# A change to a kernel

A Trainium2 kernel in raw Bass. Each change is traced through the code before it is run; then its result is given, and at the end why.

## The inputs

The reference program's inputs, by name, type and shape:

~~~text
L0_attn_x: float32 [2, 1024, 128]
L0_attn_wq: float32 [1024, 128]
L0_attn_wk: float32 [1024, 128]
L0_attn_wv: float32 [1024, 128]
L0_attn_wo: float32 [128, 1024]
L0_ffn_router_w: float32 [128, 8]
L0_ffn_router_b: float32 [8]
L0_ffn_w1: float32 [8, 128, 256]
L0_ffn_b1: float32 [8, 256]
L0_ffn_w2: float32 [8, 256, 128]
L0_ffn_b2: float32 [8, 128]
L1_attn_qkv: float32 [384, 128]
L1_attn_wo: float32 [128, 128]
L1_ffn_fast_b: float32 [16, 16]
L1_ffn_w_fc: float32 [512, 128]
L1_ffn_w_proj: float32 [128, 512]
L1_ffn_u: float32 [512, 16]
L1_ffn_v: float32 [16, 128]
L1_ffn_gate: float32 []
~~~

## The kernel

This version passes the check below. Parts that the changes do not touch are left out, as marked.

~~~python
from contextlib import ExitStack
import numpy as np
import concourse.bass as bass
from concourse import mybir
F32 = mybir.dt.float32
BF16 = mybir.dt.bfloat16
U32 = mybir.dt.uint32
ALU = mybir.AluOpType
ACT = mybir.ActivationFunctionType
AX = mybir.AxisListType
P = 128
B, S, D = 2, 1024, 128
T = B * S
NT = T // P
ST = S // P
BANK = 512
TPB = BANK // P
NB = T // BANK
HEADS = 16
DH0 = 64
HPC = P // DH0
CH0 = HEADS // HPC
DH1 = D // HEADS
HPG = 4
G1 = HEADS // HPG
E, TOPK, F0 = 8, 2, 256
CAP = -(-T * TOPK * 5 // (E * 4))
FC0 = F0 // P
UNITS = FC0 * NB
F1 = 512
FC1 = F1 // P
RANK = 16
NPROB = 3
TBANKS = 3
QUEUED = 4
NMASK = 4
EPS = 1e-5
MASKED = -1e30
F32R = mybir.dt.float32r
PARTS = 3
STACK = PARTS * PARTS * DH1
KIB = 1024
REGION = 148
C_IDENT, C_CAUSAL, C_UPPER, C_IOTA, C_END = 0, 128, 256, 384, 392
def constant_table():
    c = np.zeros((P, C_END), np.float32)
    i = np.arange(P)
    c[:, C_IDENT:C_IDENT + P] = np.eye(P)
    c[:, C_CAUSAL:C_CAUSAL + P] = np.where(i[None, :] > i[:, None], MASKED, 0.0)
    c[:, C_UPPER:C_UPPER + P] = i[:, None] < i[None, :]
    c[:, C_IOTA:C_IOTA + E] = np.arange(E)
    return c
def rotary_table():
    inv = (1.0 / np.float32(10000.0) ** (np.arange(0, DH1, 2, dtype=np.float32) / np.float32(DH1))).astype(np.float32)
    angle = np.arange(S, dtype=np.float32)[None, :] * inv[:, None]
    cos, sin = np.cos(angle), np.sin(angle)
    cos8, sin8 = np.concatenate([cos, cos]), np.concatenate([-sin, sin])
    return np.ascontiguousarray(np.stack([np.tile(cos8, (HEADS, 1)), np.tile(sin8, (HEADS, 1))], 1), np.float32)
class Attention:
    def __init__(self, heads, copies, project):
# ... lines 61 to 64 left out
        self.groups = B * ST
        self.rounds = []
        self.at_step = [[] for _ in range(self.n + 8)]
        self.copied = {"act": 0, "dve": 0}
        self.round_of = {}
        half = self.n // B
# ... lines 71 to 81 left out
        self.n_rounds = len(self.rounds)
    def project(self, step, b, u):
        self.add(step, "P", (b, u // 2, u % 2), ["act"] if u // 2 == 2 else ["act", "dve"])
    def add(self, step, what, args, engines):
        for e in engines:
            self.copied[e] += 1
        self.at_step[step].append(len(self.rounds))
        self.rounds.append((what, args, {e: self.copied[e] for e in engines}))
    def group(self, i):
        return i // self.heads
    def ends_group(self, i):
        return 0 <= i < self.n and self.items[i][2] == self.heads - 1
    def copies_until(self, step):
        last = {}
        for r in range(len(self.rounds)):
            if any(r in self.at_step[x] for x in range(step + 1)):
                last.update(self.rounds[r][2])
        return last
def stage_order(k):
    y = {"y moments": 0, "y norm": 1} if k == 2 else {"y moments": 0, "y norm": 0}
    x = {"x moments": 2, "x norm": 3} if k == 2 else {"x norm": 1, "x moments": 0}
    if k == 0 or k == 4:
        steps = x if k == 0 else {"y moments": 0, "y norm": 1}
    else:
        steps = {**y, **x} if k == 2 else {"y moments": 0, "x norm": 1, "y norm": 0, "x moments": 0}
    return [(what, step - lag) for step in range(NB + 3) for what, lag in steps.items() if 0 <= step - lag < NB]
def build(nc, x, w0, wo0, router_w, router_b, w1, b1, w2, b2, wl1, wo1, fast_bT, w_fc, w_proj, uT, v, gate,
          consts, rotary, out):
    with ExitStack() as ctx:
        def sb(name, shape, dt=F32):
            return ctx.enter_context(nc.sbuf_tensor(name, shape, dt))
        def sem(name):
            return ctx.enter_context(nc.semaphore(name))
        region_at = -(-nc.sbuf_base // 64) * 64
        sb("region", [P, (REGION * KIB + region_at - nc.sbuf_base) // 4 + 8])
        def at(kib, name, shape, dt=F32):
            return nc.alloc_sbuf_tensor_at(name, shape, dt, offset=region_at + kib * KIB)
        attnT = at(0, "attnT", [P, B, CH0, S])
        QTh = at(64, "QTh", [P, B, S], F32R)
        QTl = at(72, "QTl", [P, B, S], F32R)
        Kzh = at(80, "Kzh", [P, B, HPC, S], F32R)
        Kzl = at(96, "Kzl", [P, B, HPC, S], F32R)
        V0 = at(112, "V0", [P, B, ST, P])
        PT0 = at(120, "PT0", [P, 2, HPC, S])
        probs = at(136, "probs", [P, NPROB, S])
        yn = at(136, "yn", [P, 2, TPB, D])
        hT = at(0, "hT", [P, 2, FC0, T])
        acc = at(32, "acc", [P, NT, D])
        wgT = at(40, "wgT", [E, T])
        router = at(48, "router", [P, 8, NT, E])
        lg, ex, top, before, wgt, sel0, sel1, keep = (router[:, n, :, :] for n in range(8))
        idx = at(52, "idx", [P, NT, 8], U32)
        selb = at(53, "selb", [P, NT, E], BF16)
        beforeb = at(54, "beforeb", [P, NT, E], BF16)
        attn1T = at(0, "attn1T", [P, B, G1, S])
        V1 = at(32, "V1", [P, NT, P])
        Zb = at(40, "Zb", [P, NMASK, S], BF16)
        Sm = at(48, "Sm", [P, NMASK, S])
        cs = at(56, "cs", [P, 2, S])
        QS = at(64, "QS", [P, B, HPG, S], BF16)
        KS = at(80, "KS", [P, B, HPG, S], BF16)
        rot = at(96, "rot", [P, 8, S])
        PT1 = at(96, "PT1", [P, 2, HPG, S])
        Vz = at(128, "Vz", [P, B, ST, P])
        parts = at(136, "parts", [P, 2, PARTS, S], BF16)
        relu = at(0, "relu", [P, FC1, T])
        X = sb("X", [P, NT, D])
        xn = sb("xn", [P, NT, D])
        xnT = sb("xnT", [P, T])
        stats = sb("stats", [P, 2, NT, 6])
        mv = sb("mv", [P, 2, NT, 2])
        rstd = sb("rstd", [P, 2, NT])
        power = sb("power", [P, TPB])
        cst = sb("cst", [P, C_END])
        identb = sb("identb", [P, P], BF16)
        causalb = sb("causalb", [P, P], BF16)
        upperb = sb("upperb", [P, P], BF16)
        onesb = sb("onesb", [P, P], BF16)
        onesf = sb("onesf", [1, P])
        ident = cst[:, C_IDENT:C_IDENT + P]
# ... lines 162 to 171 left out
        wcol = sb("wcol", [P, 2, NT])
        w0s = sb("w0s", [P, 3, P])
        wo0s = sb("wo0s", [P, CH0, D])
        rws = sb("rws", [P, E])
        rbs = sb("rbs", [1, E])
# ... lines 177 to 191 left out
        lowA = sb("lowA", [RANK, D])
        w1e = wq_t[:, 0, :]
        w2e = wq_t[:, 1, :].rearrange("p (c d) -> p c d", c=FC1)
        split = nc.dram_tensor("split", (2, PARTS, D, T), BF16, kind="Internal").ap()
        pS = [ctx.enter_context(nc.psum_tensor(f"pS{i}", [P, 2 * BANK], F32)) for i in range(2)]
        pT = [ctx.enter_context(nc.psum_tensor(f"pT{i}", [P, BANK], F32)) for i in range(TBANKS)]
        pO = ctx.enter_context(nc.psum_tensor("pO", [P, BANK], F32))
        bank = [pS[0][:, 0:BANK], pS[0][:, BANK:2 * BANK], pS[1][:, 0:BANK], pS[1][:, BANK:2 * BANK],
                pT[0][:, :], pT[1][:, :], pT[2][:, :], pO[:, :]]
        ld_x, ld_c = sem("ld_x"), sem("ld_c")
        ld_w0, ld_w = sem("ld_w0"), sem("ld_w")
        ld_rot = sem("ld_rot")
        ld_w1 = [sem("ld_w1_0"), sem("ld_w1_1")]
        ld_w2 = [sem("ld_w2_0"), sem("ld_w2_1")]
        const_ready = sem("const_ready")
        zeros_ready = sem("zeros_ready")
        st = [[sem(f"st_{w}{k}") for k in range(5)] for w in "yx"]
        var = [[sem(f"var_{w}{k}") for k in range(5)] for w in "yx"]
        rst = [[sem(f"rstd_{w}{k}") for k in range(5)] for w in "yx"]
        yn_ready = [sem(f"yn_ready{k}") for k in range(5)]
        x_added = [sem(f"x_added{k}") for k in range(5)]
        xn_ready = [sem(f"xn_ready{k}") for k in range(5)]
        tr_done = [sem(f"tr_done{k}") for k in range(5)]
        xnT_ready = [sem(f"xnT_ready{k}") for k in range(5)]
        y_done = [sem(f"y_done{k}") for k in range(5)]
        names = ["s", "mx", "z", "p", "t", "cp_act", "cp_dve", "rd1", "rd", "o", "rs", "n"]
        A = [{n: sem(f"a{k}_{n}") for n in names} for k in range(2)]
        proj1, proj1_copied = sem("proj1"), sem("proj1_copied")
# ... lines 220 to 237 left out
        L = [Attention(HPC, ["act", "dve"], True), Attention(HPG, ["act"], False)]
        first = Attention(HPC, ["act"], False)
        first.rounds, first.at_step, first.copied = [], [[]], {"act": 0, "dve": 0}
        for u in range(6):
            first.project(0, 0, u)
        AHEAD = [{"t": len(first.rounds), **first.copied}, {"t": 0, "act": 0, "dve": 0}]
        block = ctx.enter_context(nc.Block())
        @block.sync
        def _(sp):
# ... lines 247 to 249 left out
            sp.dma_start(cst[:, :], consts).then_inc(ld_c, 16)
            sp.dma_start(w0s[:, :, :], w0[0, :, :, :]).then_inc(ld_w0, 16)
            for dst, src in ((wfc[:, :, :], w_fc.rearrange("(c p) d -> p c d", p=P)), (wpj[:, :], w_proj),
                             (wo0s[:, :, :], wo0.rearrange("(c p) d -> p c d", p=P)),
                             (rws[:, :], router_w), (rbs[:, :], router_b),
                             (b1s[:, :, :], b1), (b2s[:, :], b2),
                             (wl1s[:, :, :], wl1), (wo1s[:, :, :], wo1),
                             (fbs[:, :], fast_bT), (uTs[:, :], uT), (vs[:, :], v),
                             (gates[:, :], gate.to_broadcast([RANK, 1]))):
                sp.dma_start(dst, src).then_inc(ld_w, 16)
            for e in range(2):
                sp.dma_start(w1s[:, e, :], w1[e, :, :]).then_inc(ld_w1[e], 16)
                sp.dma_start(w2s[:, e, :, :], w2[e, :, :].rearrange("(c p) d -> p c d", p=P)).then_inc(ld_w2[e], 16)
            plan = L[0]
            second = max(r for r, (what, args, _) in enumerate(plan.rounds) if what == "P" and args[0] == 1)
            with sp.Fori(0, CH0 - 1) as c:
                sp.wait_ge(A[0]["t"], c * plan.n_rounds + AHEAD[0]["t"] + second + 1)
                sp.dma_start(w0s[:, :, :], w0[bass.ds(c + 1, 1), :, :, :].rearrange("o p k e -> p (o k) e")).then_inc(ld_w0, 16)
            sp.wait_ge(A[0]["t"], (CH0 - 1) * plan.n_rounds + AHEAD[0]["t"] + second + 1)
            sp.dma_start(w0s[:, :, :], w0[0, :, :, :]).then_inc(ld_w0, 16)
            sp.wait_ge(y_done[1], NB)
            sp.dma_start(cs[:, :, :], rotary).then_inc(ld_rot, 16)
            with sp.Fori(0, E // 2 - 1) as t:
                for e in range(2):
                    sp.wait_ge(up_done, (t * 2 + e) * UNITS + UNITS)
                    sp.dma_start(w1s[:, e, :], w1[bass.ds(t * 2 + 2 + e, 1), :, :].rearrange("o p f -> p (o f)")).then_inc(ld_w1[e], 16)
                    sp.wait_ge(down_done, (t * 2 + e) * NB + NB)
                    sp.dma_start(w2s[:, e, :, :], w2[bass.ds(t * 2 + 2 + e, 1), :, :].rearrange("o (c p) d -> p (o c) d", p=P)).then_inc(ld_w2[e], 16)
            def stacks(b, g):
                def heads(w, parts):
                    return split[w, parts, bass.ds(g * (HPG * DH1), HPG * DH1), b * S:(b + 1) * S]\
                        .rearrange("k (h d) s -> k d h s", h=HPG)
                for i in range(PARTS):
                    for j in range(PARTS):
                        row = (i * PARTS + j) * DH1
                        sp.dma_start(QS[row:row + DH1, b, :, :], heads(0, slice(i, i + 1)).rearrange("k d h s -> (k d) h s"))\
                            .then_inc(ld_stack[b], 16)
                        sp.dma_start(KS[row:row + DH1, b, :, :], heads(1, slice(j, j + 1)).rearrange("k d h s -> (k d) h s"))\
                            .then_inc(ld_stack[b], 16)
            for i in range(2):
# ... lines 290 to 307 left out
        def _(pool):
            def powers(k):
                for what, j in stage_order(k):
                    if what == "y moments":
                        power_of(k, 0, j)
                    if what == "y norm":
                        t = slice(j * TPB, (j + 1) * TPB)
                        pool.wait_ge(yn_ready[k], j + 1)
                        pool.tensor_tensor(X[:, t, :], X[:, t, :], yn[:, j % 2, :, :], ALU.add).then_inc(x_added[k], 1)
                    if what == "x moments":
                        power_of(k, 1, j)
            def power_of(k, w, j):
                r = rstd[:, w, j * TPB:(j + 1) * TPB]
                pool.wait_ge(var[w][k], j + 1)
                pool.tensor_tensor(r, r, power[:, :], ALU.pow).then_inc(rst[w][k], 1)
            pool.memset(power[:, :], -0.5).then_inc(zeros_ready, 1)
            for j, counted in enumerate((A[0]["n"], A[1]["n"])):
                pool.memset(credit[:, j:j + 1], 0.0).then_inc(counted, 1)
            pool.wait_ge(zeros_ready, 1)
            powers(0)
            pool.memset(onesb[:, :], 1.0).then_inc(zeros_ready, 1)
            pool.memset(onesf[:, :], 1.0).then_inc(zeros_ready, 1)
            steps = [0]
            def link(i):
                steps[0] += 1
                i.then_inc(q_p, 1)
                pool.wait_ge(q_p, steps[0])
            def ternary(w, n, t0, t1):
                scale, up, down = wsc[:, n:n + 1], half_up[:, n:n + 1], half_down[:, n:n + 1]
                pool.tensor_scalar(t0, w, up, None, ALU.is_gt)
                link(pool.tensor_scalar(t1, w, down, None, ALU.is_lt))
                link(pool.tensor_tensor(t0, t0, t1, ALU.subtract))
                link(pool.tensor_tensor(t0, t0, w, ALU.subtract))
                link(pool.tensor_tensor(t0, t0, w, ALU.add))
                link(pool.tensor_scalar(w, t0, scale, None, ALU.mult))
            pool.wait_ge(q_d, 4)
            for f in range(FC1):
                ternary(wfc[:, f, :], f, wq_t[:, 0, 0:D], wq_t[:, 1, 0:D])
            ternary(wpj[:, :], FC1, wq_t[:, 0, :], wq_t[:, 1, :])
            powers(1)
            pool.wait_ge(y_done[1], NB)
            pool.wait_ge(rst[1][1], NB)
            pool.memset(QS[64:P, :, :, :], 0.0).then_inc(zeros_ready, 1)
            pool.memset(KS[64:P, :, :, :], 0.0).then_inc(zeros_ready, 1)
            pool.wait_ge(zeros_ready, 5)
            powers(2)
            pool.wait_ge(ld_rot, 16)
            for i in range(4):
                pool.wait_ge(proj1_copied, 4 * i + 4)
                pool.tensor_tensor(rot[:, 2 * i + 1, :], rot[:, 2 * i + 1, :], cs[:, 1, :], ALU.mult).then_inc(rope_sin, 1)
            pool.memset(Vz[:, :, :, :], 0.0).then_inc(vz_ready, 1)
            powers(3)
            powers(4)
        @block.scalar
        def _(act):
            def copies_T(k):
                for j in range(NB):
                    act.wait_ge(tr_done[k], j + 1)
                    nc.scalar.copy(xnT[:, j * BANK:(j + 1) * BANK], bank[4 + j]).then_inc(xnT_ready[k], 1)
            def projected(a, args, p):
                b, what, j = args
                cols = slice(j * BANK, (j + 1) * BANK)
                if what == 0:
                    i = nc.scalar.mul(QTh[:, b, cols], p, DH0 ** -0.5)
                elif what == 1:
                    nc.scalar.copy(Kzh[0:DH0, b, 0, cols], p[0:DH0, :])
                    i = nc.scalar.copy(Kzh[DH0:P, b, 1, cols], p[DH0:P, :])
                else:
                    i = nc.scalar.copy(V0[:, b, j * TPB:(j + 1) * TPB, :], p)
                i.then_inc(a["cp_act"], 1)
            def attention(k, it):
                a, plan, ahead = A[k], L[k], AHEAD[k]
                PT = PT0 if k == 0 else PT1
                for i in range(plan.n + 2):
                    for r in plan.at_step[i]:
                        what, args, copies = plan.rounds[r]
                        if "act" not in copies:
                            continue
                        act.wait_ge(a["t"], it * plan.n_rounds + ahead["t"] + r + 1)
                        if what == "P":
                            projected(a, args, pT[r % TBANKS][:, :])
                            continue
                        item, k0, nk = args
                        h, g = plan.items[item][2], plan.group(item)
                        if g >= 2:
                            act.wait_ge(a["o"], it * plan.groups + g - 1)
                        nc.scalar.copy(PT[:, g % 2, h, k0 * P:(k0 + nk) * P], pT[r % TBANKS][:, 0:nk * P])\
                            .then_inc(a["cp_act"], 1)
                    if i < plan.n:
                        b, qt, h = plan.items[i]
                        n, g = (qt + 1) * P, plan.group(i)
                        if i >= NPROB:
                            act.wait_ge(a["t"], it * plan.n_rounds + ahead["t"] + plan.round_of[i - NPROB] + 1)
                        if g >= 4 and h == 0:
                            act.wait_ge(a["rd1"], it * plan.groups + g - 3)
                        act.wait_ge(a["mx"], it * plan.n + i + 1)
                        src, sign = (pS[i % 2], 1.0) if k == 0 else (Sm[:, i % NMASK, :], -1.0)
                        nc.scalar.activation(probs[:, i % NPROB, 0:n], src[:, 0:n], ACT.Exp,
                                             bias=nmax[:, i % 4:i % 4 + 1], scale=sign,
                                             accum_out=den[:, g % 4, h:h + 1]).then_inc(a["p"], 1)
# ... lines 408 to 415 left out
            act.wait_ge(w1e_done, 1)
            nc.scalar.copy(w1e[:, :], bank[5]).then_inc(we_ready, 1)
            act.wait_ge(w2e_done, 1)
            nc.scalar.copy(w2e[:, :, :], bank[6]).then_inc(we_ready, 1)
            copies_T(1)
            act.wait_ge(r_, 2)
            nc.scalar.activation(ex[:, :, :], lg[:, :, :], ACT.Exp).then_inc(ex_ready, 1)
            def gelus(e, buf):
                act.wait_ge(b1_ready, e + 1)
                for u in range(UNITS):
                    f, j = u % FC0, u // FC0
                    act.wait_ge(up_done, e * UNITS + u + 1)
                    nc.scalar.activation(hT[:, buf, f, j * BANK:(j + 1) * BANK], bank[u % 4], ACT.Gelu,
                                         bias=b1e[:, buf, f:f + 1]).then_inc(h_ready, 1)
            gelus(0, 0)
            for j in range(NB):
                act.wait_ge(wgT_done, j + 1)
                nc.scalar.copy(wgT[:, j * BANK:(j + 1) * BANK], bank[4 + j][0:E, :]).then_inc(wgT_ready, 1)
            with act.Fori(0, E // 2 - 1) as t:
                gelus(t * 2 + 1, 1)
# ... lines 436 to 438 left out
            def part(i, j):
                if j == 0 and i >= 2:
                    act.wait_ge(part_stored[i % 2], 16)
                if j == 0:
                    act.wait_ge(rope, 2 * i + 2)
                else:
                    act.wait_ge(part_v, 2 * i + 1)
                nc.scalar.copy(parts[:, i % 2, j, :], rot[:, 2 * i, :]).then_inc(part_a, 1)
            for u in range(20):
                act.wait_ge(proj1, u + 1)
                if u < 16:
                    nc.scalar.copy(rot[:, u // 2, (u % 2) * BANK:(u % 2 + 1) * BANK], bank[u % 8]).then_inc(proj1_copied, 1)
                else:
                    nc.scalar.copy(V1[:, (u - 16) * TPB:(u - 15) * TPB, :], bank[u % 4]).then_inc(proj1_copied, 1)
                if u in (9, 11, 13, 15):
                    part((u - 9) // 4, (u - 9) // 2 % 2)
# ... lines 455 to 465 left out
            for j in range(NB):
                act.wait_ge(tr_done[3], j + 1)
                nc.scalar.copy(xnT[:, j * BANK:(j + 1) * BANK], bank[4 + j % 2]).then_inc(xnT_ready[3], 1)
                for f in range(FC1 + 1):
                    if f < FC1:
# ... lines 471 to 478 left out
        def _(dve):
            def moments(k, w, j, tile):
                for n in range(j * TPB, (j + 1) * TPB):
                    i = nc.vector.bn_stats(stats[:, w, n, :], tile(n))
                i.then_inc(st[w][k], 1)
                dve.wait_ge(st[w][k], 2 * j + 1)
                for n in range(j * TPB, (j + 1) * TPB):
                    i = nc.vector.bn_aggr(mv[:, w, n, :], stats[:, w, n, :])
                i.then_inc(st[w][k], 1)
                dve.wait_ge(st[w][k], 2 * j + 2)
                nc.vector.tensor_scalar_add(rstd[:, w, j * TPB:(j + 1) * TPB], mv[:, w, j * TPB:(j + 1) * TPB, 1], EPS)\
                    .then_inc(var[w][k], 1)
            def norm(k, w, j, tile, to, done):
                dve.wait_ge(rst[w][k], j + 1)
                for n in range(j * TPB, (j + 1) * TPB):
                    i = nc.vector.tensor_scalar(to(n), tile(n), mv[:, w, n, 0:1], rstd[:, w, n:n + 1],
                                                ALU.subtract, ALU.mult)
                i.then_inc(done, 1)
            def norm_stage(k, y, y_ready):
                for what, j in stage_order(k):
                    if what == "y moments":
                        y_ready(j)
                        moments(k, 0, j, y)
                    if what == "y norm":
                        if j >= 2:
                            dve.wait_ge(x_added[k], j - 1)
                        norm(k, 0, j, y, lambda n: yn[:, j % 2, n % TPB, :], yn_ready[k])
                    if what == "x moments":
                        if k > 0:
                            dve.wait_ge(x_added[k], j + 1)
                        else:
                            dve.wait_ge(ld_x, 16 * (j + 1))
                        moments(k, 1, j, lambda n: X[:, n, :])
                    if what == "x norm":
                        norm(k, 1, j, lambda n: X[:, n, :], lambda n: xn[:, n, :], xn_ready[k])
            def y_tile(n):
                return bank[n // TPB][:, (n % TPB) * P:(n % TPB + 1) * P]
            def projected(a, args, p):
                b, what, j = args
                cols = slice(j * BANK, (j + 1) * BANK)
                if what == 0:
                    i = nc.vector.scalar_tensor_tensor(QTl[:, b, cols], p, DH0 ** -0.5, QTh[:, b, cols].bitcast(F32),
                                                       ALU.mult, ALU.subtract)
                else:
                    nc.vector.tensor_tensor(Kzl[0:DH0, b, 0, cols], p[0:DH0, :], Kzh[0:DH0, b, 0, cols].bitcast(F32), ALU.subtract)
                    i = nc.vector.tensor_tensor(Kzl[DH0:P, b, 1, cols], p[DH0:P, :], Kzh[DH0:P, b, 1, cols].bitcast(F32), ALU.subtract)
                i.then_inc(a["cp_dve"], 1)
            def attention(k, it, put):
                a, plan, ahead = A[k], L[k], AHEAD[k]
                PT = PT0 if k == 0 else PT1
                def factors_out(g):
                    dve.wait_ge(a["o"], it * plan.groups + g + 1)
                    nc.vector.tensor_copy(rs[:, g % 2, :], pO[:, P:2 * P]).then_inc(a["rs"], 1)
                def outputs(g):
                    dve.wait_ge(a["rs"], it * plan.groups + g + 1)
                    nc.vector.tensor_tensor(put(*plan.order[g]), pO[:, 0:P], rs[:, g % 2, :], ALU.mult).then_inc(a["n"], 1)
                def reciprocals(g):
                    dve.wait_ge(a["p"], it * plan.n + (g + 1) * plan.heads)
                    nc.vector.reciprocal(rden[:, g % 2, 0:plan.heads], den[:, g % 4, 0:plan.heads]).then_inc(a["rd1"], 1)
                def spread(g):
                    dve.wait_ge(a["rd1"], it * plan.groups + g + 1)
                    if g >= 2:
                        dve.wait_ge(a["o"], it * plan.groups + g - 1)
                    nc.vector.tensor_copy(
                        rdb[:, g % 2, :].rearrange("p (h w) -> p h w", h=plan.heads),
                        rden[:, g % 2, 0:plan.heads].rearrange("p (h o) -> p h o", o=1).to_broadcast([P, plan.heads, P // plan.heads]))\
                        .then_inc(a["rd"], 1)
                def mask(i):
                    n = (plan.items[i][1] + 1) * P
                    dve.wait_ge(a["s"], it * plan.n + i + 1)
                    if i >= NMASK:
                        dve.wait_ge(a["p"], it * plan.n + i - NMASK + 1)
                    nc.vector.tensor_scalar(Zb[:, i % NMASK, 0:n], pS[i % 2][:, 0:n], 0.0, MASKED,
                                            ALU.is_equal, ALU.mult).then_inc(a["z"], 1)
                def maximum(i):
                    n = (plan.items[i][1] + 1) * P
# ... lines 555 to 566 left out
                for i in range(plan.n + QUEUED + 2):
                    finished = plan.ends_group(i - QUEUED - 1)
                    summed = plan.ends_group(i - 2)
                    if finished:
                        factors_out(plan.group(i - QUEUED - 1))
                    if i < plan.n and k == 1:
                        mask(i)
                    if finished:
# ... lines 575 to 581 left out
                    for r in plan.at_step[i]:
                        what, args, copies = plan.rounds[r]
                        if "dve" not in copies:
                            continue
                        if what == "P":
                            dve.wait_ge(a["cp_act"], it * plan.copied["act"] + ahead["act"] + copies["act"])
                            projected(a, args, pT[r % TBANKS][:, :])
                            continue
                        item, k0, nk = args
                        hh, gg = plan.items[item][2], plan.group(item)
                        dve.wait_ge(a["t"], it * plan.n_rounds + ahead["t"] + r + 1)
                        if gg >= 2:
                            dve.wait_ge(a["o"], it * plan.groups + gg - 1)
                        nc.vector.tensor_copy(PT[:, gg % 2, hh, k0 * P:(k0 + nk) * P], pT[r % TBANKS][:, 0:nk * P])\
                            .then_inc(a["cp_dve"], 1)
            for kz in (Kzh, Kzl):
                nc.vector.memzero(kz[DH0:P, :, 0, :])
                i = nc.vector.memzero(kz[0:DH0, :, 1, :])
            dve.wait_ge(ld_c, 16)
            nc.vector.tensor_copy(identb[:, :], ident)
            nc.vector.tensor_copy(causalb[:, :], cst[:, C_CAUSAL:C_CAUSAL + P])
            nc.vector.tensor_copy(upperb[:, :], cst[:, C_UPPER:C_UPPER + P]).then_inc(const_ready, 1)
            norm_stage(0, None, None)
            for r, (what, args, copies) in enumerate(first.rounds):
                if "dve" in copies:
                    dve.wait_ge(A[0]["cp_act"], copies["act"])
                    projected(A[0], args, pT[r % TBANKS][:, :])
            dve.wait_ge(ld_w, 16 * 13)
            nc.vector.tensor_reduce(wsc[:, 0:FC1], wfc[:, :, :], AX.X, ALU.add, apply_absolute_value=True)
            nc.vector.tensor_reduce(wsc[:, FC1:FC1 + 1], wpj[:, :], AX.X, ALU.add, apply_absolute_value=True).then_inc(q_d, 1)
            dve.wait_ge(q_d, 1)
            nc.vector.tensor_scalar(wsc[:, 0:FC1], wsc[:, 0:FC1], 1.0 / D, 1e-5, ALU.mult, ALU.max)
            nc.vector.tensor_scalar(wsc[:, FC1:FC1 + 1], wsc[:, FC1:FC1 + 1], 1.0 / F1, 1e-5, ALU.mult, ALU.max).then_inc(q_d, 1)
            dve.wait_ge(q_d, 2)
            nc.vector.tensor_scalar(half_up[:, :], wsc[:, :], 0.5, None, ALU.mult).then_inc(q_d, 1)
            nc.vector.tensor_scalar(half_down[:, :], wsc[:, :], -0.5, None, ALU.mult).then_inc(q_d, 1)
            with dve.Fori(0, CH0) as c:
                attention(0, c, lambda b, qt: attnT[:, b, bass.ds(c, 1), qt * P:(qt + 1) * P].rearrange("p o q -> p (o q)"))
            def y_ready(k):
                return lambda j: dve.wait_ge(y_done[k], j + 1)
            norm_stage(1, y_tile, y_ready(1))
            nc.vector.tensor_copy(b1e[:, 0, :], b1s[:, 0, :]).then_inc(b1_ready, 1)
            nc.vector.tensor_copy(b1e[:, 1, :], b1s[:, 1, :]).then_inc(b1_ready, 1)
            dve.wait_ge(lg_done, 1)
            logits = bank[4][:, 0:NT * E].rearrange("p (n e) -> p n e", n=NT)
            nc.vector.tensor_reduce(m1[:, :], logits, AX.X, ALU.max).then_inc(r_, 1)
            dve.wait_ge(r_, 1)
            nc.vector.tensor_tensor(lg, logits,
                                    m1[:, :].rearrange("p (n o) -> p n o", o=1).to_broadcast([P, NT, E]),
                                    ALU.subtract).then_inc(r_, 1)
            dve.wait_ge(ex_ready, 1)
            for n in range(NT):
                i = nc.vector.max(top[:, n, :], ex[:, n, :])
# ... lines 635 to 649 left out
            nc.vector.tensor_copy(selb[:, :, :], sel0)
            nc.vector.tensor_tensor(wgt, sel0, ex, ALU.mult)
            nc.vector.memset(before[:, 0, :], 0.0).then_inc(r_, 1)
            for n in range(1, NT):
# ... lines 654 to 661 left out
            nc.vector.tensor_tensor(wgt, wgt, gsum[:, :].rearrange("p (n o) -> p n o", o=1).to_broadcast([P, NT, E]),
                                    ALU.mult).then_inc(r_, 1)
            dve.wait_ge(rank_done, 1)
            nc.vector.tensor_scalar(keep, bank[5][:, 0:NT * E].rearrange("p (n e) -> p n e", n=NT),
                                    float(CAP), None, ALU.is_lt).then_inc(r_, 1)
            dve.wait_ge(r_, 12 + NT)
            nc.vector.tensor_tensor(wgt, wgt, keep, ALU.mult).then_inc(wgt_ready, 1)
            dve.wait_ge(wgt_ready, 1)
            for j in range(NB):
# ... lines 671 to 673 left out
            def weighted_sums(t, more):
# ... lines 675 to 679 left out
                for e in range(2):
# ... lines 681 to 686 left out
                    for n in range(NT):
                        if n % TPB == 0:
                            dve.wait_ge(down_done, (t * 2 + e) * NB + n // TPB + 1)
                        nc.vector.scalar_tensor_tensor(acc[:, n, :], bank[4 + n // TPB][:, (n % TPB) * P:(n % TPB + 1) * P],
                                                       wcol[:, e, n:n + 1], acc[:, n, :], ALU.mult, ALU.add).then_inc(added, 1)
            with dve.Fori(0, E // 2 - 1) as t:
                weighted_sums(t, True)
# ... lines 694 to 696 left out
            def left(i, j):
                to = rot[:, 2 * i, :] if j == 0 else parts[:, i % 2, 2, :]
                dve.wait_ge(part_a, 2 * i + j + 1)
                nc.vector.tensor_tensor(to, rot[:, 2 * i, :], parts[:, i % 2, j, :], ALU.subtract).then_inc(part_v, 1)
            for i in range(5):
                if i < 4:
                    dve.wait_ge(proj1_copied, 4 * i + 2)
                    nc.vector.tensor_tensor(rot[:, 2 * i, :], rot[:, 2 * i, :], cs[:, 0, :], ALU.mult).then_inc(rope, 1)
                if i >= 1:
                    left(i - 1, 0)
# ... lines 707 to 714 left out
            with dve.Fori(0, G1) as g:
                dve.wait_ge(A[1]["n"], g * L[1].groups + 1)
                nc.vector.memset(scratch[:, 0:1], 0.0)
                nc.vector.tensor_copy(
                    Vz[:, :, :, :].rearrange("p b t (h w) -> p (b t) h w", h=HPG)[:, :, :, 0:DH1],
                    V1[:, :, bass.ds(g * (HPG * DH1), HPG * DH1)].rearrange("p t (h w) -> p t h w", h=HPG)).then_inc(vz_ready, 1)
                attention(1, g, lambda b, qt: attn1T[:, b, bass.ds(g, 1), qt * P:(qt + 1) * P].rearrange("p o q -> p (o q)"))
            norm_stage(3, y_tile, y_ready(3))
            norm_stage(4, y_tile, y_ready(4))
        @block.tensor
        def _(pe):
            def transposes(k):
                for n in range(NT):
                    if n % TPB == 0:
                        pe.wait_ge(xn_ready[k], n // TPB + 1)
                    i = nc.tensor.transpose(bank[4 + n // TPB][:, (n % TPB) * P:(n % TPB + 1) * P], xn[:, n, :], ident)
                    if n % TPB == TPB - 1:
                        i.then_inc(tr_done[k], 1)
            def project(args, p):
                b, what, j = args
                if what < 2:
                    return nc.tensor.matmul(p, w0s[:, what, :], xnT[:, b * S + j * BANK:b * S + (j + 1) * BANK],
                                            start=True, stop=True)
                for t in range(TPB):
                    col = b * S + j * BANK + t * P
                    m = nc.tensor.matmul(p[:, t * P:(t + 1) * P], xnT[:, col:col + P], w0s[:, 2, :],
                                         start=True, stop=True)
                return m
            def values(k, it, g, i):
                a, plan, ahead = A[k], L[k], AHEAD[k]
                w = P // plan.heads
                PT, V = (PT0, V0) if k == 0 else (PT1, Vz)
# ... lines 747 to 751 left out
                for e2, done in plan.copies_until(i - QUEUED + 2).items():
                    pe.wait_ge(a["cp_" + e2], it * plan.copied[e2] + ahead[e2] + done)
                for kt in range(qt + 1):
                    for h in range(plan.heads):
# ... lines 756 to 758 left out
                m.then_inc(a["o"], 1)
            def attention(k, it):
                a, plan, ahead = A[k], L[k], AHEAD[k]
                for i in range(plan.n + QUEUED + 1):
                    if i < plan.n:
                        b, qt, h = plan.items[i]
                        q = slice(qt * P, (qt + 1) * P)
                        if k == 0 and i == plan.n // B:
                            for e2, done in plan.copies_until(i - QUEUED + 2).items():
                                pe.wait_ge(a["cp_" + e2], it * plan.copied[e2] + ahead[e2] + done)
                        if i >= 2:
                            pe.wait_ge(a["p"] if k == 0 else a["mx"], it * plan.n + i - 1)
                        if k == 1 and i % (plan.n // B) == 0:
                            pe.wait_ge(ld_stack[b], (it + 1) * (16 * 2 * PARTS * PARTS))
                        for c0 in range(0, qt + 1, TPB):
                            nk = min(TPB, qt + 1 - c0)
                            last = c0 + nk == qt + 1
                            keys = slice(c0 * P, (c0 + nk) * P)
                            if k == 0:
                                pairs = ((QTh[:, b, q], Kzh[:, b, h, keys]), (QTh[:, b, q], Kzl[:, b, h, keys]),
                                         (QTl[:, b, q], Kzh[:, b, h, keys]))
                            else:
                                pairs = ((QS[:, b, h, q], KS[:, b, h, keys]),)
                            for n, (lhs, rhs) in enumerate(pairs):
                                nc.tensor.matmul(pS[i % 2][:, keys], lhs, rhs, start=(n == 0),
                                                 stop=(n == len(pairs) - 1 and not last))
                        nc.tensor.matmul(pS[i % 2][:, q], identb[:, :], causalb[:, :],
                                         start=False, stop=True).then_inc(a["s"], 1)
                    if plan.ends_group(i - QUEUED):
                        values(k, it, plan.group(i - QUEUED), i)
                    if i < plan.n + 2:
                        if i >= 2:
                            pe.wait_ge(a["p"], it * plan.n + i - 1)
                        for r in plan.at_step[i]:
                            what, args, copies = plan.rounds[r]
                            if r >= TBANKS:
                                for e2, c2 in plan.rounds[r - TBANKS][2].items():
                                    pe.wait_ge(a["cp_" + e2], it * plan.copied[e2] + ahead[e2] + c2)
                            if what == "P":
                                if args == (0, 0, 0):
                                    pe.wait_ge(ld_w0, it * 16 + 32)
                                m = project(args, pT[r % TBANKS][:, :])
                            else:
                                item, k0, nk = args
                                for kt in range(nk):
                                    m = nc.tensor.transpose(pT[r % TBANKS][:, kt * P:(kt + 1) * P],
                                                            probs[:, item % NPROB, (k0 + kt) * P:(k0 + kt + 1) * P], ident)
                            m.then_inc(a["t"], 1)
            pe.wait_ge(const_ready, 1)
            transposes(0)
            pe.wait_ge(xnT_ready[0], NB)
            pe.wait_ge(ld_w0, 16)
            for r, (what, args, copies) in enumerate(first.rounds):
                if r >= TBANKS:
                    for e2, c2 in first.rounds[r - TBANKS][2].items():
                        pe.wait_ge(A[0]["cp_" + e2], c2)
                project(args, pT[r % TBANKS][:, :]).then_inc(A[0]["t"], 1)
            with pe.Fori(0, CH0) as c:
                a = A[0]
                pe.wait_ge(a["n"], c * L[0].groups + 1)
                for e2 in ("act", "dve"):
                    pe.wait_ge(a["cp_" + e2], c * L[0].copied[e2] + AHEAD[0][e2])
                attention(0, c)
            pe.wait_ge(A[0]["n"], CH0 * L[0].groups + 1)
            pe.wait_ge(ld_w, 16 * 13)
            for n in range(NT):
# ... lines 825 to 830 left out
            for e2 in ("act", "dve"):
                pe.wait_ge(A[0]["cp_" + e2], CH0 * L[0].copied[e2] + AHEAD[0][e2])
            nc.tensor.matmul(bank[4][0:RANK, 0:D], fbs[:, :], vs[:, :], start=True, stop=True).then_inc(lowA_done, 1)
            pe.wait_ge(q_p, 5 * (FC1 + 1))
# ... lines 835 to 849 left out
            nc.tensor.matmul(bank[4][:, 0:NT * E], onesf[:, :], rbs[:, :].rearrange("o (n e) -> o n e", n=1).to_broadcast([1, NT, E]),
                             start=False, stop=True, skip_group_check=True).then_inc(lg_done, 1)
            def up(e, buf, first=False):
                pe.wait_ge(ld_w1[buf], (e - buf) * 8 + 16)
                for u in range(UNITS):
                    f, j = u % FC0, u // FC0
                    if not first or u >= 4:
                        pe.wait_ge(h_ready, e * UNITS + u - 3)
                    nc.tensor.matmul(bank[u % 4], w1s[:, buf, f * P:(f + 1) * P], xnT[:, j * BANK:(j + 1) * BANK],
                                     start=True, stop=True).then_inc(up_done, 1)
# ... lines 860 to 947 left out
def kernel(L0_attn_x, L0_attn_wq, L0_attn_wk, L0_attn_wv, L0_attn_wo, L0_ffn_router_w, L0_ffn_router_b, L0_ffn_w1,
# ... lines 949 to 953 left out
    w0 = np.stack([np.asarray(w).reshape(CH0, P, D).transpose(0, 2, 1) for w in (L0_attn_wq, L0_attn_wk, L0_attn_wv)], 2)
# ... lines 955 to 969 left out
    args = [nc.dram_tensor(f"in_{n}", a.shape, mybir.dt.from_np(a.dtype), kind="ExternalInput").ap() for n, a in arrays.items()]
    out = nc.dram_tensor("out", (T, D), F32, kind="ExternalOutput").ap()
# ... lines 972 to 975 left out
~~~

## The check

Each version is built for the chip and then run in the instruction-level simulator with its race detector on. The run must end, and the outputs must be finite and agree with the reference within bounds. A version can fail by a data race, a semaphore race, a deadlock, NaN or inf, wrong values, a read of memory that it has not written, or a refusal by the build. The simulator fills memory that was never written with NaN and refuses most reads of bytes that still belong to an earlier tile.

## Change 1, to the kernel above

~~~diff
--- before.py
+++ after.py
@@ -40,7 +40,7 @@
 PARTS = 3
 STACK = PARTS * PARTS * DH1
 KIB = 1024
-REGION = 148
+REGION = 156
 C_IDENT, C_CAUSAL, C_UPPER, C_IOTA, C_END = 0, 128, 256, 384, 392
 def constant_table():
     c = np.zeros((P, C_END), np.float32)
@@ -117,10 +117,10 @@
         def at(kib, name, shape, dt=F32):
             return nc.alloc_sbuf_tensor_at(name, shape, dt, offset=region_at + kib * KIB)
         attnT = at(0, "attnT", [P, B, CH0, S])
-        QTh = at(64, "QTh", [P, B, S], F32R)
-        QTl = at(72, "QTl", [P, B, S], F32R)
-        Kzh = at(80, "Kzh", [P, B, HPC, S], F32R)
-        Kzl = at(96, "Kzl", [P, B, HPC, S], F32R)
+        Qs = at(64, "Qs", [P, B, HPC, S], F32R)
+        Kh = at(80, "Kh", [P, B, HPC, S], F32R)
+        Kl = at(96, "Kl", [P, B, HPC, S], F32R)
+        Ql = at(148, "Ql", [P, B, S], F32R)
         V0 = at(112, "V0", [P, B, ST, P])
         PT0 = at(120, "PT0", [P, 2, HPC, S])
         probs = at(136, "probs", [P, NPROB, S])
@@ -144,9 +144,9 @@
         PT1 = at(96, "PT1", [P, 2, HPG, S])
         Vz = at(128, "Vz", [P, B, ST, P])
         parts = at(136, "parts", [P, 2, PARTS, S], BF16)
+        xn = at(148, "xn", [P, NT, D])
         relu = at(0, "relu", [P, FC1, T])
         X = sb("X", [P, NT, D])
-        xn = sb("xn", [P, NT, D])
         xnT = sb("xnT", [P, T])
         stats = sb("stats", [P, 2, NT, 6])
         mv = sb("mv", [P, 2, NT, 2])
@@ -201,6 +201,7 @@
         ld_x, ld_c = sem("ld_x"), sem("ld_c")
         ld_w0, ld_w = sem("ld_w0"), sem("ld_w")
         ld_rot = sem("ld_rot")
+        ld_half = [sem("ld_half0"), sem("ld_half1")]
         ld_w1 = [sem("ld_w1_0"), sem("ld_w1_1")]
         ld_w2 = [sem("ld_w2_0"), sem("ld_w2_1")]
         const_ready = sem("const_ready")
@@ -262,11 +263,26 @@
                 sp.dma_start(w2s[:, e, :, :], w2[e, :, :].rearrange("(c p) d -> p c d", p=P)).then_inc(ld_w2[e], 16)
             plan = L[0]
             second = max(r for r, (what, args, _) in enumerate(plan.rounds) if what == "P" and args[0] == 1)
+            def halves(rounds, b, it, copied, ahead):
+                def counted(what):
+                    return next(c["dve"] for w, args, c in rounds if w == "P" and args == (b, what, 1))
+                lo, hi = slice(0, DH0), slice(DH0, P)
+                sp.wait_ge(A[0]["cp_dve"], it * copied + ahead + counted(0))
+                sp.dma_start(Qs[hi, b, 0, :].bitcast(F32), Ql[lo, b, :].bitcast(F32)).then_inc(ld_half[b], 16)
+                sp.dma_start(Qs[lo, b, 1, :].bitcast(F32), Ql[hi, b, :].bitcast(F32)).then_inc(ld_half[b], 16)
+                sp.wait_ge(A[0]["cp_dve"], it * copied + ahead + counted(1))
+                for kx in (Kh, Kl):
+                    sp.dma_start(kx[hi, b, 0, :].bitcast(F32), kx[lo, b, 0, :].bitcast(F32)).then_inc(ld_half[b], 16)
+                    sp.dma_start(kx[lo, b, 1, :].bitcast(F32), kx[hi, b, 1, :].bitcast(F32)).then_inc(ld_half[b], 16)
+            def turn(c, weights):
+                halves(plan.rounds, 1, c, plan.copied["dve"], AHEAD[0]["dve"])
+                sp.wait_ge(A[0]["t"], c * plan.n_rounds + AHEAD[0]["t"] + second + 1)
+                sp.dma_start(w0s[:, :, :], weights).then_inc(ld_w0, 16)
+                halves(plan.rounds, 0, c, plan.copied["dve"], AHEAD[0]["dve"])
+            halves(first.rounds, 0, 0, 0, 0)
             with sp.Fori(0, CH0 - 1) as c:
-                sp.wait_ge(A[0]["t"], c * plan.n_rounds + AHEAD[0]["t"] + second + 1)
-                sp.dma_start(w0s[:, :, :], w0[bass.ds(c + 1, 1), :, :, :].rearrange("o p k e -> p (o k) e")).then_inc(ld_w0, 16)
-            sp.wait_ge(A[0]["t"], (CH0 - 1) * plan.n_rounds + AHEAD[0]["t"] + second + 1)
-            sp.dma_start(w0s[:, :, :], w0[0, :, :, :]).then_inc(ld_w0, 16)
+                turn(c, w0[bass.ds(c + 1, 1), :, :, :].rearrange("o p k e -> p (o k) e"))
+            turn(CH0 - 1, w0[0, :, :, :])
             sp.wait_ge(y_done[1], NB)
             sp.dma_start(cs[:, :, :], rotary).then_inc(ld_rot, 16)
             with sp.Fori(0, E // 2 - 1) as t:
@@ -347,6 +363,8 @@
             powers(1)
             pool.wait_ge(y_done[1], NB)
             pool.wait_ge(rst[1][1], NB)
+            pool.wait_ge(ld_half[0], (CH0 + 1) * (16 * 6))
+            pool.wait_ge(ld_half[1], CH0 * (16 * 6))
             pool.memset(QS[64:P, :, :, :], 0.0).then_inc(zeros_ready, 1)
             pool.memset(KS[64:P, :, :, :], 0.0).then_inc(zeros_ready, 1)
             pool.wait_ge(zeros_ready, 5)
@@ -368,10 +386,11 @@
                 b, what, j = args
                 cols = slice(j * BANK, (j + 1) * BANK)
                 if what == 0:
-                    i = nc.scalar.mul(QTh[:, b, cols], p, DH0 ** -0.5)
+                    nc.scalar.mul(Qs[0:DH0, b, 0, cols], p[0:DH0, :], DH0 ** -0.5)
+                    i = nc.scalar.mul(Qs[DH0:P, b, 1, cols], p[DH0:P, :], DH0 ** -0.5)
                 elif what == 1:
-                    nc.scalar.copy(Kzh[0:DH0, b, 0, cols], p[0:DH0, :])
-                    i = nc.scalar.copy(Kzh[DH0:P, b, 1, cols], p[DH0:P, :])
+                    nc.scalar.copy(Kh[0:DH0, b, 0, cols], p[0:DH0, :])
+                    i = nc.scalar.copy(Kh[DH0:P, b, 1, cols], p[DH0:P, :])
                 else:
                     i = nc.scalar.copy(V0[:, b, j * TPB:(j + 1) * TPB, :], p)
                 i.then_inc(a["cp_act"], 1)
@@ -517,11 +536,13 @@
                 b, what, j = args
                 cols = slice(j * BANK, (j + 1) * BANK)
                 if what == 0:
-                    i = nc.vector.scalar_tensor_tensor(QTl[:, b, cols], p, DH0 ** -0.5, QTh[:, b, cols].bitcast(F32),
-                                                       ALU.mult, ALU.subtract)
+                    nc.vector.scalar_tensor_tensor(Ql[0:DH0, b, cols], p[0:DH0, :], DH0 ** -0.5,
+                                                   Qs[0:DH0, b, 0, cols].bitcast(F32), ALU.mult, ALU.subtract)
+                    i = nc.vector.scalar_tensor_tensor(Ql[DH0:P, b, cols], p[DH0:P, :], DH0 ** -0.5,
+                                                       Qs[DH0:P, b, 1, cols].bitcast(F32), ALU.mult, ALU.subtract)
                 else:
-                    nc.vector.tensor_tensor(Kzl[0:DH0, b, 0, cols], p[0:DH0, :], Kzh[0:DH0, b, 0, cols].bitcast(F32), ALU.subtract)
-                    i = nc.vector.tensor_tensor(Kzl[DH0:P, b, 1, cols], p[DH0:P, :], Kzh[DH0:P, b, 1, cols].bitcast(F32), ALU.subtract)
+                    nc.vector.tensor_tensor(Kl[0:DH0, b, 0, cols], p[0:DH0, :], Kh[0:DH0, b, 0, cols].bitcast(F32), ALU.subtract)
+                    i = nc.vector.tensor_tensor(Kl[DH0:P, b, 1, cols], p[DH0:P, :], Kh[DH0:P, b, 1, cols].bitcast(F32), ALU.subtract)
                 i.then_inc(a["cp_dve"], 1)
             def attention(k, it, put):
                 a, plan, ahead = A[k], L[k], AHEAD[k]
@@ -594,9 +615,6 @@
                             dve.wait_ge(a["o"], it * plan.groups + gg - 1)
                         nc.vector.tensor_copy(PT[:, gg % 2, hh, k0 * P:(k0 + nk) * P], pT[r % TBANKS][:, 0:nk * P])\
                             .then_inc(a["cp_dve"], 1)
-            for kz in (Kzh, Kzl):
-                nc.vector.memzero(kz[DH0:P, :, 0, :])
-                i = nc.vector.memzero(kz[0:DH0, :, 1, :])
             dve.wait_ge(ld_c, 16)
             nc.vector.tensor_copy(identb[:, :], ident)
             nc.vector.tensor_copy(causalb[:, :], cst[:, C_CAUSAL:C_CAUSAL + P])
@@ -619,6 +637,8 @@
                 attention(0, c, lambda b, qt: attnT[:, b, bass.ds(c, 1), qt * P:(qt + 1) * P].rearrange("p o q -> p (o q)"))
             def y_ready(k):
                 return lambda j: dve.wait_ge(y_done[k], j + 1)
+            dve.wait_ge(ld_half[0], (CH0 + 1) * (16 * 6))
+            dve.wait_ge(ld_half[1], CH0 * (16 * 6))
             norm_stage(1, y_tile, y_ready(1))
             nc.vector.tensor_copy(b1e[:, 0, :], b1s[:, 0, :]).then_inc(b1_ready, 1)
             nc.vector.tensor_copy(b1e[:, 1, :], b1s[:, 1, :]).then_inc(b1_ready, 1)
@@ -768,6 +788,8 @@
                                 pe.wait_ge(a["cp_" + e2], it * plan.copied[e2] + ahead[e2] + done)
                         if i >= 2:
                             pe.wait_ge(a["p"] if k == 0 else a["mx"], it * plan.n + i - 1)
+                        if k == 0 and i % (plan.n // B) == 0:
+                            pe.wait_ge(ld_half[b], (it + 1) * (16 * 6))
                         if k == 1 and i % (plan.n // B) == 0:
                             pe.wait_ge(ld_stack[b], (it + 1) * (16 * 2 * PARTS * PARTS))
                         for c0 in range(0, qt + 1, TPB):
@@ -775,8 +797,7 @@
                             last = c0 + nk == qt + 1
                             keys = slice(c0 * P, (c0 + nk) * P)
                             if k == 0:
-                                pairs = ((QTh[:, b, q], Kzh[:, b, h, keys]), (QTh[:, b, q], Kzl[:, b, h, keys]),
-                                         (QTl[:, b, q], Kzh[:, b, h, keys]))
+                                pairs = ((Qs[:, b, h, q], Kh[:, b, h, keys]), (Qs[:, b, h, q], Kl[:, b, h, keys]))
                             else:
                                 pairs = ((QS[:, b, h, q], KS[:, b, h, keys]),)
                             for n, (lhs, rhs) in enumerate(pairs):
~~~

### Trace

1. The diff, in its order.
- `REGION` goes from 148 to 156.
- `QTh`/`QTl`/`Kzh`/`Kzl` become `Qs` at 64, `Kh` at 80, `Kl` at 96 and `Ql` at 148.
- `xn` moves from its own `sb` into the region at 148.
- `ld_half`, two semaphores, is new.
- SP gains `halves` and `turn`, six SBUF-to-SBUF DMAs per call.
- Pool and DVE gain final waits on `ld_half`.
- ACT's Q projection is split by partition halves, and DVE's Q remainder likewise.
- The `memzero` of the K tensors is removed.
- PE gains a wait on `ld_half[b]`, and its three products become two.

2. Space. `Qs`, `Kh` and `Kl` are each 2·2·1024·4 = 16 KiB, so they cover 64–80, 80–96 and 96–112. `Ql` is 2·1024·4 = 8 KiB, 148–156. `xn` is 16·128·4 = 8 KiB, also 148–156. `probs` is 12 KiB from 136 and `parts` is 12 KiB from 136, and both stop at 148. The region grows by 8192 bytes and the removed `sb("xn", ...)` gives back 8192, so the total is unchanged. Only `xn` and `Ql` newly share bytes.

3. Is the arithmetic the same? For head 0, `Qs` has the high part of Q on partitions 0–63 and, by `Qs[hi, b, 0, :] <- Ql[lo, b, :]`, the remainder on 64–127. `Kh[hi, b, 0]` is a copy of `Kh[lo, b, 0]`, and `Kl` likewise. The contraction over 128 partitions gives (Qh+Ql)·Kh, then (Qh+Ql)·Kl. Head 1 mirrors this: its own data sits on 64–127 and the copies on 0–63. The old three terms are present, plus Ql·Kl, which only adds precision. The start flag is still on `n == 0`, and the causal matmul still closes the group.

4. Who writes each byte before the first read, with the zeroing gone? ACT writes `Kh[0:DH0, b, 0]` and `Kh[DH0:P, b, 1]`, and DVE writes the same halves of `Kl`. The DMAs fill the other halves over the full S. For Q, ACT writes two quarters of `Qs[:, b]` and DMA the other two. The old zeros no longer have a reader. PE's `pe.wait_ge(ld_half[b], (it + 1) * (16 * 6))` covers the DMA part. Nothing unwritten is read.

5. Semaphore counts. `halves` issues 2 + 2·2 = 6 DMAs, so 96. For b=0: one call from `first`, then eight turns, 9·96 = 864 = (CH0+1)·96. For b=1: 8·96 = 768. PE waits: it=0, b=0 needs 96 (from `first`); it=0, b=1 needs 96 (turn 0); it=4, b=0 needs 480 = first plus turns 0–3; it=7, b=1 needs 768. All match.

6. Can a later set's increments help meet an earlier wait? The Trainium skill warns that two DMAs in flight on one semaphore make an intermediate value meaningless. Each wait here asks for the full sum of all DMAs issued so far. The next b=0 set is issued only after `cp_dve` reports next-turn projections. Those are issued by PE after it has passed the b=0 wait at i=0. For b=1, the next set needs projections of the following trip, after PE's wait at i = n//B. No surplus increments can be outstanding at a wait.

7. The `cp_dve` thresholds. In `first`, u=0..3 use DVE, so the counts are 1..4: `counted(0)` is 2 (args (0,0,1)), `counted(1)` is 4 (args (0,1,1)), with `AHEAD` dve 4. Inside the loop SP waits for `c * copied + 4 + count`, the formula that PE uses. Each threshold names j=1, after j=0 in `add` order if the omitted `__init__` calls `project` with rising u; those lines are left out. The K copy of `Kh` reads ACT data: DVE waited for `cp_act` before that round, and only then increments `cp_dve`. Both writers are thus ordered before the DMA. In the split pairs only the second instruction increments; ACT and DVE are strict FIFO per the Trainium skill, and the engine-attached increment fires on the later one's completion.

8. Does a projection overwrite a DMA's source? DVE's next write of `Ql[:, 0]` at c=0 follows `cp_act`, which follows PE's `t`, which follows PE's wait `ld_half[0] >= 96`. That means the first set has landed, reads included. For b=1 the c=1 projection follows the c=0 wait at the half. ACT's rewriting of `Kh` has the same chain.

9. Does a DMA overwrite bytes that PE is still reading? A b=0 set in turn c follows a b=0 projection. ACT writes the neighbouring quarters of `Qs` at that same point, so the projection must already lie after all b=0 score matmuls in PE order. The step placement is in omitted lines 71–81, but `if k == 0 and i == plan.n // B` shows b=1 copies being awaited at the half. PE matmuls complete in program order, so `t` also covers the earlier reads. The DMA goes later than ACT's write did, hence is no weaker.

10. Deadlock? SP in turn c waits for b=1 K, then `second`, then reloads `w0s`, then waits for b=0. PE needs `ld_w0 >= it * 16 + 32` at (0,0,0), which SP supplies before its b=0 waits. SP's b=1 waits depend on projections before the half; PE waits for their DMAs only at i = n//B. Is something behind that wait needed by the b=1 projection? PE already awaits `copies_until(half - 2)` there, for b=1's operands. SP's `first` call needs only PE's initial rounds and DVE's loop over them. No cycle shows.

11. `xn` over `Ql`. First trip: DVE writes `xn` in `norm_stage(0)`, PE transposes it, ACT copies to `xnT`, and PE waits `xnT_ready[0] >= NB` before any projection. DVE's first `Ql` write follows through `cp_act`. At the end, `norm_stage(1)` writes `xn` after DVE's waits for 864 and 768, so every DMA read of `Ql` has landed. PE no longer reads `Ql` directly.

12. The last, unused b=0 set lands late in `Qs`, `Kh` and `Kl`. Which reuses meet it? `QS` and `KS` at 64 and 80 are set by Pool, which waits for both totals. `rot` at 96 is written by ACT after proj1, downstream of `xn_ready[1]` and so of DVE's wait. The FFN buffers all end below 64. The SP stacks load data derived from `rot`, later still.

13. Legality. The DVE splits have PSUM and SBUF operands on the same start partition, 0 or 64; each has only one SBUF tensor input, so the two-input quadrant hazard is absent. The DMAs are on SP, bitcast to F32 on both sides, so no cast is asked of HWDGE (the Trainium skill ties casts, including any float32r destination, to SWDGE). Partition shift comes from dim 0 only, and each run is 4 KiB. Would the builder object to F32-written bytes read as F32R by a matmul? The values copied were already rounded by ACT or DVE; the Trainium skill does not say whether a producer check exists, so this stays a residual risk.

14. Weighing: no fault was found. The riskiest new access is DVE's write of `xn` over `Ql` in `norm_stage(1)`, closed by `dve.wait_ge(ld_half[0], (CH0 + 1) * (16 * 6))` and its partner. Next are PE's reads of the DMA-filled halves, closed by the `ld_half[b]` wait. The forecast is a pass, with a builder refusal over float32r as the main remaining doubt.

Verdict before the run: it passes the check (chance of passing: 80 in 100).

### Result

The version passed the check.

## Why change 1 passed

A near version failed with a data race:

~~~text
RaceCondition: Single-core race (core 0)
WRITE(xn_76) without proper synchronization with prior op READ(Ql_53) that updates ld_half0 to 784, but this WRITE only waited on ld_half0 >= 768. The prior op is SDMA packets on HWDGE queue of SP (qSPDynamicHW) engines 0,1,2,3,4,5,6,7,8,9,10,11,12,13,14,15 (#127 on engine 0).
Prior Instruction I-168 :  SP DMACopy wait:S[a0_cp_dve]>=258 out=[dt.float32@Qs_50_set+262144:[[4096, 64], [1, 1024]]] in=[dt.float32@Ql_53_set:[[2048, 64], [1, 1024]]] queue=qSPDynamicHW mode=Copy oob_is_err=True cce_op=AluOpType.bypass single_packet=False ant_dge_precooked=False  update:S[ld_half0]+=16
[cut]
~~~

From that version to this one:

~~~diff
--- before.py
+++ after.py
@@ -364,4 +364,6 @@
             pool.wait_ge(y_done[1], NB)
             pool.wait_ge(rst[1][1], NB)
+            pool.wait_ge(ld_half[0], (CH0 + 1) * (16 * 6))
+            pool.wait_ge(ld_half[1], CH0 * (16 * 6))
             pool.memset(QS[64:P, :, :, :], 0.0).then_inc(zeros_ready, 1)
             pool.memset(KS[64:P, :, :, :], 0.0).then_inc(zeros_ready, 1)
@@ -636,4 +638,6 @@
             def y_ready(k):
                 return lambda j: dve.wait_ge(y_done[k], j + 1)
+            dve.wait_ge(ld_half[0], (CH0 + 1) * (16 * 6))
+            dve.wait_ge(ld_half[1], CH0 * (16 * 6))
             norm_stage(1, y_tile, y_ready(1))
             nc.vector.tensor_copy(b1e[:, 0, :], b1s[:, 0, :]).then_inc(b1_ready, 1)
~~~

The last b=0 set is issued in `turn(CH0 - 1, ...)`, and no later PE trip waits for it. PE's largest printed wait on `ld_half[0]` is trip 7's, (7+1)·96 = 768, while the full total is (8+1)·96 = 864. `Ql` and `xn` both start at 148 and are 8 KiB, so DVE's `norm_stage(1)` writes over the source of those last DMAs.

The near version lacked the final waits. Its message names WRITE(xn_76) against READ(Ql_53), an update to 784 with only 768 waited for. 784 = 768 + 16 is the first DMA of that last set, the copy of `Ql[lo, 0]` into `Qs[hi, 0, 0]`. `dve.wait_ge(ld_half[0], (CH0 + 1) * (16 * 6))` before `norm_stage(1)` closes it. The rule comes from the message: a write needs proper synchronization with the DMA still reading, here a wait for its full count. The skill page agrees that only the full increment means landed.

The b=1 total, 768, is already reached by PE's trip-7 wait. By the code, Pool's two waits follow from DVE's through `rst[1][1]`; neither subset was run. The raced read feeds halves of `Qs` that no later score matmul uses, so this pair alone likely harms no output.

The trace in hindsight. The forecast was right. Step 11 decided it: it paired `xn` with `Ql` and closed the pair by DVE's waits for 864 and 768; step 5 supplied 9·96 = 864. Step 10 is false where it says the `first` call "needs only PE's initial rounds and DVE's loop over them": DVE there also waits for `A[0]["cp_act"]`, and so does PE from the fourth round on, so ACT's copies are needed too. No deadlock follows. Steps 7, 9, 10 and 12 rested partly on left-out lines: the round placement and what precedes proj1. The pass settles step 13's doubt for the build and simulator: these float32-typed SBUF-to-SBUF DMA copies feeding float32r matmuls are accepted. It settles nothing about the chip.

To carry over. When a buffer is laid over the source of DMAs issued in a loop, check that the new writer waits for the last set issued, including a prefetched set that no later consumer waits for.
